# Expert-FFN tile loop with data-dependent tail tiles, per-call DMA semaphores, reordered fill phase and a merged softmax reciprocal

A Trainium2 kernel in raw Bass, reviewed for correctness before it was run.

## The reference

~~~python
import numpy as np
import jax
import jax.numpy as jnp
def _softmax(x, axis=-1):
    return jax.nn.softmax(x, axis=axis)
def _gelu(x):
    return jax.nn.gelu(x, approximate=True)
def _silu(x):
    return jax.nn.silu(x)
def _sigmoid(x):
    return jax.nn.sigmoid(x)
def _layernorm(x, axis=-1, eps=1e-05):
    m = jnp.mean(x, axis=axis, keepdims=True)
    v = jnp.var(x, axis=axis, keepdims=True)
    return (x - m) / jnp.sqrt(v + eps)
def _scatter_add(tgt, idx, src, axis=0):
    return tgt.at[idx].add(src)
def _segment_sum(src, seg, n):
    return jax.ops.segment_sum(src, seg, n)
kernel_name = 'mk_macaron_d1_jaxref_r4_ead143'
def setup_inputs(seed: int=0):
    np.random.seed(seed)
    _w = jnp.asarray
    def _L0_attn_setup():
        import jax, jax.numpy as jnp
        import numpy as np
        B, T, D, H = (1, 1024, 256, 16)
        HD = D // H
        W_LOCAL = 64
        N_GLOBAL = 64
        key = jax.random.key(seed)
        ks = jax.random.split(key, 7)
        s = 0.02
        return {'hidden_states': jax.random.normal(ks[0], (B, T, D), dtype=jnp.float32), 'Wqkv': jax.random.normal(ks[1], (D, 3 * D), dtype=jnp.float32) * s, 'bqkv': jnp.zeros((3 * D,), dtype=jnp.float32), 'Wout': jax.random.normal(ks[2], (D, D), dtype=jnp.float32) * s, 'bout': jnp.zeros((D,), dtype=jnp.float32), 'Wg': jax.random.normal(ks[3], (D, 1), dtype=jnp.float32) * s, 'bg': jnp.zeros((1,), dtype=jnp.float32)}
    _L0_attn_in = _L0_attn_setup()
    def _L0_ffn_setup():
        import jax, jax.numpy as jnp
        import numpy as np
        import math
        EMBED_DIM = 256
        FFN_DIM = 1024
        N_EXPERTS = 8
        TOP_K = 2
        CAP_FACTOR = 1.25
        key = jax.random.key(seed)
        k0, k1, k2, k3 = jax.random.split(key, 4)
        B, S = (4, 512)
        x = jax.random.normal(k0, (B, S, EMBED_DIM), dtype=jnp.float32)
        Wr = jax.random.normal(k1, (EMBED_DIM, N_EXPERTS), dtype=jnp.float32) * 0.02
        W1 = jax.random.normal(k2, (N_EXPERTS, EMBED_DIM, FFN_DIM), dtype=jnp.float32) * 0.02
        W2 = jax.random.normal(k3, (N_EXPERTS, FFN_DIM, EMBED_DIM), dtype=jnp.float32) * 0.02
        return {'x': x, 'Wr': Wr, 'W1': W1, 'W2': W2}
    _L0_ffn_in = _L0_ffn_setup()
    _d = {'L0_attn_hidden_states': _L0_attn_in['hidden_states'], 'L0_attn_Wqkv': _L0_attn_in['Wqkv'], 'L0_attn_bqkv': _L0_attn_in['bqkv'], 'L0_attn_Wout': _L0_attn_in['Wout'], 'L0_attn_bout': _L0_attn_in['bout'], 'L0_attn_Wg': _L0_attn_in['Wg'], 'L0_attn_bg': _L0_attn_in['bg'], 'L0_ffn_Wr': _L0_ffn_in['Wr'], 'L0_ffn_W1': _L0_ffn_in['W1'], 'L0_ffn_W2': _L0_ffn_in['W2']}
    _x0 = _d['L0_attn_hidden_states']
    _d['L0_attn_hidden_states'] = jax.random.normal(jax.random.fold_in(jax.random.key(seed), 1), (4, 2048, 256), dtype=_x0.dtype)
    del _x0
    return _d
def reference(L0_attn_hidden_states, L0_attn_Wqkv, L0_attn_bqkv, L0_attn_Wout, L0_attn_bout, L0_attn_Wg, L0_attn_bg, L0_ffn_Wr, L0_ffn_W1, L0_ffn_W2):
    def _L0_attn_ref(hidden_states, Wqkv, bqkv, Wout, bout, Wg, bg):
        import jax, jax.numpy as jnp
        import numpy as np
        B, T, D, H = (1, 1024, 256, 16)
        HD = D // H
        W_LOCAL = 64
        N_GLOBAL = 64
        b, t, d = hidden_states.shape
        scale = 1.0 / jnp.sqrt(jnp.asarray(HD, hidden_states.dtype))
        qkv = hidden_states @ Wqkv + bqkv
        q, k, v = jnp.split(qkv, 3, axis=-1)
        q, k, v = (x.reshape(b, t, H, HD).transpose(0, 2, 1, 3) for x in (q, k, v))
        idx = jnp.arange(t)
        local_mask = jnp.abs(idx[None, :] - idx[:, None]) <= W_LOCAL
        scores = jnp.einsum('bhqd,bhkd->bhqk', q, k) * scale
        scores = jnp.where(local_mask[None, None], scores, -jnp.inf)
        attn_local = jnp.einsum('bhqk,bhkd->bhqd', jax.nn.softmax(scores, axis=-1), v)
        ng = min(N_GLOBAL, t)
        k_g = k[:, :, :ng, :]
        v_g = v[:, :, :ng, :]
        scores_g = jnp.einsum('bhqd,bhgd->bhqg', q, k_g) * scale
        attn_global = jnp.einsum('bhqg,bhgd->bhqd', jax.nn.softmax(scores_g, axis=-1), v_g)
        gate = jax.nn.sigmoid(hidden_states @ Wg + bg).reshape(b, 1, t, 1)
        out = (1.0 - gate) * attn_local + gate * attn_global
        out = out.transpose(0, 2, 1, 3).reshape(b, t, d)
        return out @ Wout + bout
    def _L0_ffn_ref(x, Wr, W1, W2):
        import jax, jax.numpy as jnp
        import numpy as np
        import math
        EMBED_DIM = 256
        FFN_DIM = 1024
        N_EXPERTS = 8
        TOP_K = 2
        CAP_FACTOR = 1.25
        B, S, D = x.shape
        t = B * S
        xf = x.reshape(t, D)
        probs = jax.nn.softmax(xf.astype(jnp.float32) @ Wr, axis=-1)
        topk_probs, topk_experts = jax.lax.top_k(probs, TOP_K)
        cap = max(math.ceil(t * TOP_K * CAP_FACTOR / N_EXPERTS), 1)
        y = jnp.zeros_like(xf)
        for e in range(N_EXPERTS):
            mask = topk_experts == e
            gate = jnp.sum(jnp.where(mask, topk_probs, 0.0), axis=-1)
            has = jnp.any(mask, axis=-1)
            g_masked = jnp.where(has, gate, -jnp.inf)
            vals, idx = jax.lax.top_k(g_masked, cap)
            g = jnp.where(jnp.isfinite(vals), vals, 0.0)
            xe = xf[idx]
            h = jax.nn.relu(xe @ W1[e]) @ W2[e]
            y = y.at[idx].add(g[:, None] * h)
        return y.reshape(B, S, D)
    x = L0_attn_hidden_states
    x = x + 0.5 * _L0_ffn_ref(_layernorm(x, axis=-1), L0_ffn_Wr, L0_ffn_W1, L0_ffn_W2)
    x = x + _L0_attn_ref(_layernorm(x, axis=-1), L0_attn_Wqkv, L0_attn_bqkv, L0_attn_Wout, L0_attn_bout, L0_attn_Wg, L0_attn_bg)
    x = x + 0.5 * _L0_ffn_ref(_layernorm(x, axis=-1), L0_ffn_Wr, L0_ffn_W1, L0_ffn_W2)
    return x
_drawn_inputs = setup_inputs
def setup_inputs(seed=0):
    import zlib
    import numpy as np
    out = dict(_drawn_inputs(seed))
    spreads = {'L0_attn_bqkv': (0.0, 0.1), 'L0_attn_bout': (0.0, 0.1)}
    factors = {'L0_attn_Wqkv': 6.934, 'L0_attn_Wg': 8.0}
    for name, (base, spread) in spreads.items():
        noise = np.random.default_rng([zlib.crc32(name.encode()), seed]).standard_normal(out[name].shape)
        drawn = base * np.exp(spread * noise) if base else spread * noise
        out[name] = jnp.asarray(drawn.astype(out[name].dtype))
    for name, factor in factors.items():
        out[name] = (out[name] * factor).astype(out[name].dtype)
    return out
~~~

## The kernel before

This version passed the check below.

Parts that the change does not touch are left out, as marked.

~~~python
import concourse.bass as bass
from concourse import mybir
from contextlib import ExitStack
FP32, FP16, BF16, I32 = mybir.dt.float32, mybir.dt.float16, mybir.dt.bfloat16, mybir.dt.int32
ALU = mybir.AluOpType
ACT = mybir.ActivationFunctionType
AX = mybir.AxisListType
P = 128
BATCH, SEQ, D = 4, 2048, 256
TOK = BATCH * SEQ
HEADS, HD = 16, 16
PAIRS = HEADS // 2
WINDOW = 64
N_GLOBAL = 64
EXPERTS, FFN, TOP_K = 8, 1024, 2
CAP = -(-TOK * TOP_K * 5 // (4 * EXPERTS))
EPS = 1e-5
KD = D // P
KF = FFN // P
GROUP = 4
GTOK = GROUP * P
GROUPS = TOK // GTOK
SLOTS = 256
HALVES = SLOTS // P
TILES = (TOK * TOP_K + EXPERTS * (SLOTS - 1)) // SLOTS
LIST_PAD = EXPERTS * TOK
SEQP = SEQ + 2 * WINDOW
QT = 64
SPAN = 4 * QT
SPAN_K = SPAN + 2 * WINDOW
SPANS = TOK // SPAN
LOCAL = QT + 2 * WINDOW
KEYS = LOCAL + N_GLOBAL
VW = 2 * (HD + 1)
VROW = PAIRS * 2 * VW
W_FFN = 32.0
W_ATT = 4.0
GATE_SCALE = 0.5 / (W_FFN * W_FFN)
SCORE_SCALE = HD ** -0.5 / (W_ATT * W_ATT)
PAD_Q, PAD_K = 60000.0, -60000.0
MASKED = -1e30
class Memory:
# ... lines 43 to 45 left out
    def sb(self, name, shape, dt=FP32):
        return self.ctx.enter_context(self.nc.sbuf_tensor(f"{self.phase}_{name}", shape, dt))
    def ps(self, name, shape=(P, 512), dt=FP32):
        return self.ctx.enter_context(self.nc.psum_tensor(f"{self.phase}_{name}", list(shape), dt))
    def sem(self, name):
        s = self.ctx.enter_context(self.nc.semaphore(f"{self.phase}_{name}"))
        self.semaphores.append(s)
        return s
    def lasting_sem(self, name):
        return self.ctx.enter_context(self.nc.semaphore(name))
class Chain:
    def __init__(self, eng, sem, base=0):
        self.eng, self.sem, self.base, self.n = eng, sem, base, 0
    def __call__(self, ins):
        self.n += 1
        ins.then_inc(self.sem, 1)
        self.eng.wait_ge(self.sem, self.base + self.n)
def clear_semaphores(nc):
    with nc.Block() as block:
        @block.gpsimd
        def _(pool):
# ... lines 67 to 69 left out
def constants(m):
    c = {}
    c["ident"] = m.sb("ident", [P, P])
    c["ident16"] = m.sb("ident16", [P, P], BF16)
    c["before"] = m.sb("before", [P, P], BF16)
    c["ones16"] = m.sb("ones16", [P, P], BF16)
    c["mask"] = m.sb("mask", [P, 2, KEYS], BF16)
    c["first"] = m.sb("first", [P, EXPERTS])
    c["base"] = m.sb("base", [P, EXPERTS])
    c["token"] = m.sb("token", [P, GROUP])
    c["power"] = m.sb("power", [P, GROUP])
    c["count"] = m.sb("count", [P, EXPERTS])
    c["start_of"] = m.sb("start_of", [1, TILES], I32)
    c["expert_of"] = m.sb("expert_of", [1, TILES], I32)
    c["list_out"] = [[m.lasting_sem(f"list_out{b}{n}") for n in range(2 * GROUP)] for b in range(2)]
    c["x_in"] = [[m.lasting_sem(f"x_in{b}{h}") for h in range(HALVES)] for b in range(2)]
    c["added"] = [[m.lasting_sem(f"added{b}{h}") for h in range(HALVES)] for b in range(2)]
    c["v_in"] = [m.lasting_sem(f"v_in{b}") for b in range(2)]
    c["stored"] = [m.lasting_sem(f"stored{b}") for b in range(2)]
    c["w1"] = m.sb("w1", [P, EXPERTS, 2, KD * FFN], FP16)
    c["w2"] = m.sb("w2", [P, EXPERTS, 2, KF * D], FP16)
    return c
FILL_LINKS = 19
def fill_phase(nc, ctx, c, scratch):
    m = Memory(nc, ctx, "fill")
    zeros = m.sb("zeros", [P, 4 * VROW], FP16)
    empty = m.sb("empty", [P, 512, 2], I32)
    padk = m.sb("padk", [P, 2 * WINDOW], FP16)
    pool_done, filled = m.sem("pool_done"), m.sem("filled")
    zero32 = zeros[:, 0:2 * D].bitcast(FP32)
    with nc.Block() as block:
        @block.gpsimd
        def _(pool):
            link = Chain(pool, pool_done)
            for t in (c["ident"], c["ident16"]):
                link(pool.memset(t[:, :], 0.0))
                link(pool.affine_select(out=t[:, :], in_=t[:, :], compare_op=ALU.not_equal, fill=1.0,
                                        base=0, pattern=[[-1, P]], channel_multiplier=1))
            link(pool.memset(c["before"][:, :], 1.0))
            link(pool.affine_select(out=c["before"][:, :], in_=c["before"][:, :], compare_op=ALU.is_gt,
                                    fill=0.0, base=0, pattern=[[1, P]], channel_multiplier=-1))
            link(pool.memset(c["ones16"][:, :], 1.0))
            link(pool.memset(c["mask"][:, :, :], 0.0))
            for half in (0, QT):
                local = c["mask"][half:half + QT, :, 0:LOCAL]
                link(pool.affine_select(out=local, in_=local, compare_op=ALU.is_ge, fill=MASKED,
                                        base=0, pattern=[[0, 2], [1, LOCAL]], channel_multiplier=-1))
                link(pool.affine_select(out=local, in_=local, compare_op=ALU.is_ge, fill=MASKED,
                                        base=2 * WINDOW, pattern=[[0, 2], [-1, LOCAL]],
                                        channel_multiplier=1))
            for t, base, step in ((c["first"], EXPERTS, -1), (c["base"], 0, TOK)):
                link(pool.iota(t[:, :], pattern=[[step, EXPERTS]], base=base, channel_multiplier=0,
                               allow_small_or_imprecise_dtypes=True))
            link(pool.memset(c["power"][:, :], -0.5))
            link(pool.memset(empty[:, :, :], 0))
            link(pool.iota(empty[:, :, 0], pattern=[[0, 512 // SLOTS], [1, SLOTS]], base=TOK,
                           channel_multiplier=0))
            link(pool.memset(zeros[:, :], 0.0))
            link(pool.memset(padk[:, :], PAD_K))
            assert link.n == FILL_LINKS, link.n
        @block.sync
        def _(sp):
            sp.wait_ge(pool_done, FILL_LINKS)
            n = 0
            for name in ("list1", "list2"):
                sp.dma_start(scratch[name][0:LIST_PAD, :].rearrange("(p s) e -> p s e", p=P),
                             empty[:, :, :]).then_inc(filled, 16)
                sp.dma_start(scratch[name][LIST_PAD:LIST_PAD + SLOTS, :].rearrange("(p s) e -> p s e", p=1),
                             empty[0:1, 0:SLOTS, :]).then_inc(filled, 16)
                n += 2
            for name in ("xn1", "acc1", "xn2", "acc2"):
                for h in range(HALVES):
                    sp.dma_start(scratch[name][TOK + h * P:TOK + (h + 1) * P, :], zero32).then_inc(filled, 16)
                    n += 1
            ks = scratch["ks"].rearrange("(r p) (b t) -> r p b t", p=P, b=BATCH)
            zk = zeros[:, 0:BATCH * WINDOW].rearrange("p (b t) -> p b t", b=BATCH)
            for side in (0, SEQP - WINDOW):
                for r in range(2 * D // P):
# ... lines 148 to 150 left out
                sp.dma_start(vs[side:side + WINDOW, :, :],
                             zeros[0:WINDOW, :].rearrange("p (b n) -> p b n", b=BATCH)).then_inc(filled, 16)
                sp.dma_start(scratch["padk"][0:1, side:side + WINDOW], padk[0:1, 0:WINDOW]).then_inc(filled, 16)
                n += 2
            sp.dma_start(scratch["padk"][0:1, WINDOW:WINDOW + SEQ].rearrange("a (p s) -> (a p) s", p=16),
                         zeros[0:16, 0:SEQ // 16]).then_inc(filled, 16)
            n += 1
            sp.wait_ge(filled, 16 * n)
def group_turn(i, s):
    return i + s // 2, s % 2
def group_exists(i, s):
    return s >= 0 and (not isinstance(i, int) or 2 * i + s < GROUPS)
def group_steps(eng, ahead, step):
    for s in range(-ahead, 0):
        step(0, s)
    with eng.Fori(0, GROUPS // 2 - 2) as i:
        for s in range(2):
            step(i, s)
    for s in range(4):
        step(GROUPS // 2 - 2 + s // 2, s % 2)
CHOOSE_LINKS, ENTER_LINKS = 12, 4
def router_phase(nc, ctx, c, scratch, which, x_src, weights):
# ... lines 173 to 217 left out
    else:
# ... lines 219 to 230 left out
        WOUT_LOADS = 2 * PAIRS + 1
# ... lines 232 to 234 left out
    with nc.Block() as block:
        @block.sync
        def _(sp):
            sp.dma_start(wr[:, :, :], weights["wr"].rearrange("(k p) e -> p k e", p=P)).then_inc(wr_in, 16)
            if not first_time:
                for k in two:
                    for j in range(PAIRS):
                        sp.dma_start(wout32[j * HD:(j + 1) * HD, k, :],
                                     weights["wout"][(2 * j + k) * HD:(2 * j + k + 1) * HD, :]).then_inc(wout_in, 16)
                sp.dma_start(bout32[:, :], weights["bout"].unsqueeze(0)).then_inc(wout_in, 16)
            def store(i, s):
# ... lines 246 to 249 left out
            def load(i, s):
                i, b = group_turn(i, s)
                sp.wait_ge(x_out[b], 16 * i)
                sp.dma_start(x[b][:, :, :], group(x_src, 2 * i + b)).then_inc(x_in[b], 16)
            def load_attention(i, s):
                i, b = group_turn(i, s)
# ... lines 256 to 278 left out
        def _(pool):
# ... lines 280 to 287 left out
            def send(i, s):
# ... lines 289 to 291 left out
                for k in two:
                    for j in range(GROUP):
                        pool.indirect_dma_start(
                            out=list_d[:, :],
                            out_offset=bass.IndirectOffsetOnAxis(ap=slot_i[b][:, k, j:j + 1], axis=0),
                            in_=entry[b][:, k, j, :], in_offset=None).then_inc(list_out[b][k * GROUP + j], 16)
            def step(i, s):
                if group_exists(i, s + 3):
# ... lines 300 to 427 left out
        def _(dve):
            dve.wait_ge(start, 1 if first_time else 2)
            dve.tensor_copy(run[:, :], c["base"][:, :]).then_inc(counted, 1)
            dve.wait_ge(counted, 1)
            if not first_time:
# ... lines 433 to 446 left out
            def add_projection(i, s):
                i, b = group_turn(i, s)
                dve.wait_ge(projected[b], i + 1)
                dve.wait_ge(x_in[b], 16 * i + 16)
                for h in range(GROUP // 2):
                    rows = x[b][:, 2 * h:2 * h + 2, :].rearrange("p j d -> p (j d)")
                    ins = dve.scalar_tensor_tensor(rows, psP[h][:, :], 1.0 / W_ATT, rows, ALU.mult, ALU.add)
                ins.then_inc(x_ready[b], 1)
            def statistics(i, s):
                i, b = group_turn(i, s)
                if first_time:
                    dve.wait_ge(x_in[b], 16 * i + 16)
                else:
                    dve.wait_ge(x_ready[b], i + 1)
# ... lines 461 to 468 left out
                dve.wait_ge(mean_ready[b], i + 1)
                dve.tensor_scalar(ve[b][:, :], mv[b][:, :, 1], EPS, None, ALU.add).then_inc(ve_ready[b], 1)
            def shifts(i, s):
                i, b = group_turn(i, s)
# ... lines 473 to 551 left out
            group_steps(dve, 4, step)
            dve.tensor_tensor(c["count"][:, :], run[:, :], c["base"][:, :], ALU.subtract).then_inc(counted, 1)
            dve.wait_ge(counted, 2)
SEARCH_BITS = 31
SEARCH_LINKS = 5
def table_phase(nc, ctx, c, scratch, which, cap=CAP):
# ... lines 558 to 570 left out
    S = TOK * EXPERTS // P
# ... lines 572 to 592 left out
    with nc.Block() as block:
        @block.gpsimd
        def _(pool):
# ... lines 596 to 599 left out
            for t, least in ((same, 0), (earlier, 1)):
                v = t[:, :].rearrange("p (e r) -> p e r", r=P // EXPERTS)
                link(pool.memset(t[:, :], 1.0))
                link(pool.affine_select(out=v, in_=v, compare_op=ALU.is_ge, fill=0.0, base=0,
                                        pattern=[[-(P // EXPERTS), EXPERTS], [0, P // EXPERTS]],
                                        channel_multiplier=1))
                end = P // EXPERTS - 1 if least == 0 else -1
                link(pool.affine_select(out=v, in_=v, compare_op=ALU.is_ge, fill=0.0, base=end,
                                        pattern=[[P // EXPERTS, EXPERTS], [least, P // EXPERTS]],
                                        channel_multiplier=-1))
            link(pool.memset(one_row[:, :], 1.0))
            link(pool.memset(one_i[:, :], 1))
            assert link.n == pool_links, link.n
        @block.vector
        def _(dve):
# ... lines 615 to 617 left out
            link(dve.tensor_reduce(most[:, :], count, AX.X, ALU.max))
            link(dve.tensor_scalar(over_cap[:, :], most[:, :], float(cap), None, ALU.is_gt))
            link(dve.tensor_scalar(counts_i[:, :], count, float(SLOTS - 1), None, ALU.add))
            link(dve.tensor_scalar(counts_i[:, :], counts_i[:, :], SLOTS.bit_length() - 1, None,
                                   ALU.arith_shift_right))
            link(dve.tensor_copy(tiles_of[:, :], counts_i[:, :]))
# ... lines 624 to 626 left out
            for e in range(EXPERTS - 1):
                link(dve.tensor_scalar(step[:, :], tile[:, :], last[:, e:e + 1], None, ALU.is_ge))
                link(dve.tensor_tensor(expert[:, :], expert[:, :], step[:, :], ALU.add))
                link(dve.scalar_tensor_tensor(begin[:, :], step[:, :], tiles_of[:, e:e + 1], begin[:, :],
                                              ALU.mult, ALU.add))
            link(dve.tensor_tensor(begin[:, :], tile[:, :], begin[:, :], ALU.subtract))
            link(dve.tensor_scalar(begin[:, :], begin[:, :], float(SLOTS), float(-LIST_PAD), ALU.mult, ALU.add))
            link(dve.scalar_tensor_tensor(begin[:, :], expert[:, :], float(TOK), begin[:, :], ALU.mult, ALU.add))
            link(dve.tensor_scalar(live[:, :], tile[:, :], last[:, EXPERTS - 1:EXPERTS], None, ALU.is_lt))
            link(dve.tensor_tensor(begin[:, :], begin[:, :], live[:, :], ALU.mult))
            link(dve.tensor_scalar(c["start_of"][:, :], begin[:, :], float(LIST_PAD), None, ALU.add))
            link(dve.tensor_copy(c["expert_of"][:, :], expert[:, :]))
            dve.sem_inc(tables_done, 1)
            flag = dve.value_load(over_cap[0:1, 0:1], min_val=0, max_val=1)
            with dve.If(flag > 0):
                s = Chain(dve, search)
                dve.wait_ge(entries_in, 16)
                s(dve.tensor_copy(gates[:, :], entries[:, :, 1].bitcast(FP32)))
                s(dve.memset(floor_i[:, :], 0))
                s(dve.memset(bit[:, :], 1 << (SEARCH_BITS - 1)))
                with dve.Fori(0, SEARCH_BITS) as i:
                    t = Chain(dve, search, 3 + i * SEARCH_LINKS)
                    t(dve.tensor_tensor(guess[:, :], floor_i[:, :], bit[:, :], ALU.bitwise_or))
                    dve.tensor_scalar(above[:, :], gates[:, :], guess[:, :].bitcast(FP32), None, ALU.is_ge, ALU.add,
                                      accum_out=in_row[:, 0:1]).then_inc(rows_ready, 1)
                    dve.wait_ge(sums_ready, i + 1)
# ... lines 653 to 655 left out
                    t(dve.tensor_tensor(bit[:, :], bit[:, :], one_i[:, :], ALU.logical_shift_right))
                    assert t.n == SEARCH_LINKS
                s = Chain(dve, search, 3 + SEARCH_BITS * SEARCH_LINKS)
                level = floor_i[:, :].bitcast(FP32)
                s(dve.tensor_scalar(above[:, :], gates[:, :], level, None, ALU.is_gt, ALU.add,
                                    accum_out=in_row[:, 0:1]))
                s(dve.tensor_scalar(equal[:, :], gates[:, :], level, None, ALU.is_equal, ALU.add,
                                    accum_out=in_row[:, 1:2]))
                dve.sem_inc(rows_ready, 1)
# ... lines 665 to 673 left out
        def _(pe):
            pe.wait_ge(tables_done, 1)
            flag = pe.value_load(over_cap[0:1, 0:1], min_val=0, max_val=1)
            with pe.If(flag > 0):
                with pe.Fori(0, SEARCH_BITS) as i:
                    pe.wait_ge(rows_ready, i + 1)
                    pe.matmul(ps[:, 0:1], same[:, :], in_row[:, 0:1], start=True, stop=True).then_inc(sums_ready, 1)
# ... lines 681 to 684 left out
        def _(sp):
            sp.wait_ge(tables_done, 1)
            flag = sp.value_load(over_cap[0:1, 0:1], min_val=0, max_val=1)
            with sp.If(flag > 0):
                sp.dma_start(entries[:, :, :], lists).then_inc(entries_in, 16)
                sp.wait_ge(gates_done, 1)
                sp.dma_start(lists, entries[:, :, :]).then_inc(entries_out, 16)
                sp.wait_ge(entries_out, 16)
def ffn_phase(nc, ctx, c, scratch, which):
    m = Memory(nc, ctx, f"ffn{which}")
    xn_d, acc_d, list_d = scratch[f"xn{which}"], scratch[f"acc{which}"], scratch[f"list{which}"]
    two = range(2)
    PAIRS_F = KF // 2
    wanted = [m.sb(f"wanted{b}", [P, HALVES, 2], I32) for b in two]
    entry = [m.sb(f"entry{b}", [P, HALVES, 2], I32) for b in two]
    x = [m.sb(f"x{b}", [P, HALVES, D]) for b in two]
    xT = [[m.sb(f"xT{b}{h}", [P, KD, SLOTS], FP16) for h in two] for b in two]
    hT = [[m.sb(f"hT{b}{h}", [P, KF, SLOTS], FP16) for h in two] for b in two]
    y = [m.sb(f"y{b}", [P, HALVES, D]) for b in two]
    psT = m.ps("psT")
    psH = [m.ps(f"psH{f}") for f in range(PAIRS_F)]
    psY = [m.ps(f"psY{b}") for b in two]
    def both(name):
        return [m.sem(f"{name}{b}") for b in two]
    wanted_in = both("wanted_in")
    entry_in, turned, xT_hi, xT_lo = both("entry_in"), both("turned"), both("xT_hi"), both("xT_lo")
    summed, y_ready = both("summed"), both("y_ready")
    x_in, added = c["x_in"], c["added"]
    tiles_of_buffer = [(TILES + 1 - b) // 2 for b in two]
    base = [16 * n * (which - 1) for n in tiles_of_buffer]
    hidden = [m.sem(f"hidden{f}") for f in range(PAIRS_F)]
    h_hi = [m.sem(f"h_hi{f}") for f in range(PAIRS_F)]
    h_lo = [m.sem(f"h_lo{f}") for f in range(PAIRS_F)]
    turns = (TILES - 3) // 2
    assert TILES == 2 * turns + 3
    def tile_loop(eng, body):
        with eng.Fori(0, turns) as i:
            for b in two:
                body(2 * i + b, i, b)
        for n in range(2 * turns, TILES):
            body(n, n // 2, n % 2)
    def follows(n, by):
        return not isinstance(n, int) or n + by < TILES
    with nc.Block() as block:
        @block.sync
        def _(sp):
            def load_entries(dst, n, done):
                start = sp.value_load(c["start_of"][0:1, bass.ds(n, 1)], min_val=0, max_val=LIST_PAD)
                sp.dma_start(dst[:, :, :],
                             list_d[bass.ds(start, SLOTS), :].rearrange("(h p) e -> p h e", p=P)).then_inc(done, 16)
            def tile(n, i, b):
                if follows(n, 2):
                    for h in two:
                        sp.wait_ge(x_in[b][h], base[b] + 16 * i + 16)
                    load_entries(wanted[b], n + 2, wanted_in[b])
                for h in two:
                    sp.wait_ge(added[b][h], base[b] + 16 * i)
                load_entries(entry[b], n, entry_in[b])
            for b in two:
                load_entries(wanted[b], b, wanted_in[b])
            tile_loop(sp, tile)
        @block.gpsimd
        def _(pool):
            def gather(i, b):
                pool.wait_ge(wanted_in[b], 16 * i + 16)
                pool.wait_ge(turned[b], i)
                pool.nop(nofuse=True)
                for h in two:
                    pool.indirect_dma_start(
                        out=x[b][:, h, :], out_offset=None, in_=xn_d[:, :],
                        in_offset=bass.IndirectOffsetOnAxis(ap=wanted[b][:, h, 0:1], axis=0)
                    ).then_inc(x_in[b][h], 16)
            def tile(n, i, b):
                if follows(n, 2):
                    gather(i + 1, b)
                pool.wait_ge(y_ready[b], i + 1)
                pool.wait_ge(entry_in[b], 16 * i + 16)
                for h in two:
                    pool.wait_ge(added[1 - b][h], base[1 - b] + 16 * (i + b))
                pool.nop(nofuse=True)
                for h in two:
                    pool.indirect_dma_start(
                        out=acc_d[:, :], in_=y[b][:, h, :], in_offset=None, compute_op=ALU.add,
                        out_offset=bass.IndirectOffsetOnAxis(ap=entry[b][:, h, 0:1], axis=0)
                    ).then_inc(added[b][h], 16)
            for b in two:
                gather(0, b)
            tile_loop(pool, tile)
            for b in two:
                for h in two:
                    pool.wait_ge(added[b][h], base[b] + 16 * tiles_of_buffer[b])
        @block.tensor
        def _(pe):
            def turn_tokens(i, b):
                for h in two:
                    pe.wait_ge(x_in[b][h], base[b] + 16 * i + 16)
                pe.wait_ge(xT_hi[1 - b], i + b)
                pe.wait_ge(xT_lo[1 - b], i + b)
                for k in range(KD):
                    for h in two:
                        ins = pe.transpose(psT[:, k * SLOTS + h * P:k * SLOTS + (h + 1) * P],
                                           x[b][:, h, k * P:(k + 1) * P], c["ident"][:, :])
                ins.then_inc(turned[b], 1)
            def tile(n, i, b):
                e = pe.value_load(c["expert_of"][0:1, bass.ds(n, 1)], min_val=0, max_val=EXPERTS - 1)
                w1 = c["w1"][:, bass.ds(e, 1), :, :].rearrange("p a h n -> p (a h) n")
                w2 = c["w2"][:, bass.ds(e, 1), :, :].rearrange("p a h n -> p (a h) n")
                terms = ((0, 0), (0, 1), (1, 0))
                pe.wait_ge(xT_hi[b], i + 1)
                pe.wait_ge(xT_lo[b], i + 1)
                for f2 in range(PAIRS_F):
                    pe.wait_ge(h_hi[f2], n)
                    pe.wait_ge(h_lo[f2], n)
                    for f in two:
                        col = (2 * f2 + f) * P
                        for k in range(KD):
                            for wh, xh in terms:
                                ins = pe.matmul(psH[f2][:, f * SLOTS:(f + 1) * SLOTS],
                                                w1[:, wh, k * FFN + col:k * FFN + col + P], xT[b][xh][:, k, :],
                                                start=(k == 0 and (wh, xh) == terms[0]),
# ... lines 805 to 820 left out
            turn_tokens(0, 0)
            tile_loop(pe, tile)
        @block.scalar
        def _(act):
            def tokens_hi(i, b):
                act.wait_ge(turned[b], i + 1)
                act.activation(xT[b][0][:, :, :].rearrange("p k n -> p (k n)"), psT[:, :],
                               ACT.Copy).then_inc(xT_hi[b], 1)
            def tile(n, i, b):
                for f2 in range(PAIRS_F):
                    act.wait_ge(hidden[f2], n + 1)
                    act.activation(hT[b][0][:, 2 * f2:2 * f2 + 2, :].rearrange("p f n -> p (f n)"),
                                   psH[f2][:, :], ACT.Relu).then_inc(h_hi[f2], 1)
                if follows(n, 1):
                    tokens_hi(i + b, 1 - b)
                act.wait_ge(summed[b], i + 1)
                act.wait_ge(entry_in[b], 16 * i + 16)
                for h in two:
                    act.wait_ge(added[b][h], base[b] + 16 * i)
                for h in two:
                    ins = act.activation(y[b][:, h, :], psY[b][:, h * D:(h + 1) * D], ACT.Copy,
                                         scale=entry[b][:, h, 1:2].bitcast(FP32))
                ins.then_inc(y_ready[b], 1)
            tokens_hi(0, 0)
            tile_loop(act, tile)
        @block.vector
        def _(dve):
            def tokens_lo(i, b):
                dve.wait_ge(xT_hi[b], i + 1)
                dve.tensor_tensor(xT[b][1][:, :, :].rearrange("p k n -> p (k n)"), psT[:, :],
                                  xT[b][0][:, :, :].rearrange("p k n -> p (k n)"),
                                  ALU.subtract).then_inc(xT_lo[b], 1)
            def tile(n, i, b):
                for f2 in range(PAIRS_F):
                    dve.wait_ge(h_hi[f2], n + 1)
# ... lines 856 to 861 left out
            tokens_lo(0, 0)
            tile_loop(dve, tile)
def qkv_phase(nc, ctx, c, scratch, weights):
    m = Memory(nc, ctx, "qkv")
    two = range(2)
    NG = 3 * D + 1
# ... lines 868 to 904 left out
    with nc.Block() as block:
        @block.sync
        def _(sp):
# ... lines 908 to 914 left out
            def load(i, s):
                i, b = group_turn(i, s)
                sp.wait_ge(xn_ready[b], i)
                sp.dma_start(x[b][:, :, :], group(scratch["acc1"], 2 * i + b)).then_inc(x_in[b], 16)
            def store(i, s):
                i, b = group_turn(i, s)
                tok = 2 * GTOK * i + GTOK * b
                padded = tok + 2 * WINDOW * (i // (SEQ // GTOK // 2)) + WINDOW
                for half in two:
                    rows = scratch["qs" if half == 0 else "ks"].rearrange("(h r p) t -> r p h t", h=2, p=P)
                    first = tok if half == 0 else padded
                    for r in range(KD):
                        n = 2 * half + r
                        sp.wait_ge(qk_hi[n % 2], 4 * i + 2 * b + n // 2 + 1)
                        sp.wait_ge(qk_lo[n % 2], 4 * i + 2 * b + n // 2 + 1)
                        sp.dma_start(rows[r][:, :, bass.ds(first, GTOK)], qk[b][:, n, :, :]).then_inc(qk_out[b], 16)
                sp.wait_ge(v_rows[b], i + 1)
                sp.dma_start(scratch["vs"][bass.ds(padded, GTOK), :].rearrange("(j p) n -> p j n", p=P),
# ... lines 933 to 941 left out
            for b in two:
                sp.wait_ge(qk_out[b], 64 * turns)
                sp.wait_ge(v_out[b], 16 * turns)
                sp.wait_ge(gate_out[b], 16 * turns)
        @block.gpsimd
        def _(pool):
# ... lines 948 to 1071 left out
        def _(dve):
# ... lines 1073 to 1079 left out
            def statistics(i, s):
                i, b = group_turn(i, s)
                dve.wait_ge(x_in[b], 16 * i + 16)
                for j in range(GROUP):
                    ins = dve.bn_stats(stats[b][:, j, :], x[b][:, j, :])
                ins.then_inc(stats_ready[b], 1)
            def variance(i, s):
# ... lines 1087 to 1092 left out
                dve.wait_ge(mean_ready[b], i + 1)
                dve.tensor_scalar(ve[b][:, :], mv[b][:, :, 1], EPS, None, ALU.add).then_inc(ve_ready[b], 1)
            def shifts(i, s):
                i, b = group_turn(i, s)
# ... lines 1097 to 1119 left out
            def gates(i, s):
                i, b = group_turn(i, s)
                dve.wait_ge(exp_ready[b], i + 1)
                dve.wait_ge(gate_out[b], 16 * i)
                dve.tensor_scalar(z[b][:, :], z[b][:, :], 1.0, None, ALU.add).then_inc(z_ready[b], 1)
                dve.wait_ge(z_ready[b], i + 1)
                dve.reciprocal(gate[b][:, :, 1], z[b][:, :]).then_inc(gate_there[b], 1)
                dve.wait_ge(gate_there[b], i + 1)
                dve.tensor_scalar(gate[b][:, :, 0], gate[b][:, :, 1], -1.0, 1.0,
# ... lines 1129 to 1147 left out
def attention_phase(nc, ctx, c, scratch):
    m = Memory(nc, ctx, "att")
    two, four = range(2), range(4)
    TILES_S = SPAN // QT
    DUOS_S = TILES_S * PAIRS // 2
    BODY = 2 * DUOS_S
    TURNS = SPANS // 2
    AHEAD = 6
    PARTS = 3
# ... lines 1157 to 1183 left out
    QK_LOADS = 2 * PARTS * (TILES_S + 2) + 4
    V_LOADS = TILES_S + 2
# ... lines 1186 to 1193 left out
    def places(i, b):
        batch = i // (SEQ // SPAN // 2)
        tok = 2 * SPAN * i + SPAN * b
        return (tok, tok + 2 * WINDOW * batch, 2 * SPAN * (i % (SEQ // SPAN // 2)) + SPAN * b,
                SEQP * batch + WINDOW)
    def steps(eng, step):
        for s in range(-AHEAD, 0):
            step(0, s)
# ... lines 1202 to 1206 left out
    with nc.Block() as block:
        @block.gpsimd
        def _(pool):
# ... lines 1210 to 1216 left out
            def load_values(i, b):
                _, first, _, global_keys = places(i, b)
                vs = scratch["vs"]
                for t in range(TILES_S):
                    pool.dma_start(v0[b][:, t, :], vs[bass.ds(first + QT * t, P), :]).then_inc(v_in[b], 16)
                pool.dma_start(v1[b][0:QT, :, 0, :],
                               vs[bass.ds(first + P, SPAN), :].rearrange("(t p) n -> p t n", p=QT)).then_inc(v_in[b], 16)
                pool.dma_start(v1[b][QT:P, :, 1, :],
                               vs[bass.ds(global_keys, N_GLOBAL), :].unsqueeze(1).to_broadcast(
                                   [N_GLOBAL, TILES_S, VROW])).then_inc(v_in[b], 16)
            def outputs(i, b):
                pool.wait_ge(stored[b], 32 * i)
                for t in range(TILES_S):
                    for half in two:
                        pool.wait_ge(taken[half], TILES_S * (2 * i + b) + t + 1)
                        pool.tensor_tensor(out[b][:, t, half, :, :], parts[half][:, :, 0, :],
                                           parts[half][:, :, 1, :], ALU.add).then_inc(added[half], 1)
                pool.wait_ge(added[1], TILES_S * (2 * i + b + 1))
                pool.nop(nofuse=True)
                for a in two:
# ... lines 1237 to 1251 left out
        def _(sp):
# ... lines 1253 to 1256 left out
            def load(i, b):
                tok, first, at, global_keys = places(i, b)
                n = 0
                for a in two:
                    for part, (qh, kh) in enumerate(((0, 0), (0, 1), (1, 0))):
                        r0 = QT * a + HD * part
                        for t in range(TILES_S):
                            sp.dma_start(q[b][r0:r0 + HD, :, t, a, :],
                                         qs[qh, a][:, :, bass.ds(tok + QT * t, QT)]).then_inc(qk_in[b], 16)
                        sp.dma_start(k[b][r0:r0 + HD, :, 0:SPAN_K], ks[kh, a][:, :, bass.ds(first, SPAN_K)]
                                     ).then_inc(qk_in[b], 16)
# ... lines 1268 to 1292 left out
        def _(pe):
# ... lines 1294 to 1319 left out
            def values(i, s):
# ... lines 1321 to 1328 left out
                for u in two:
# ... lines 1330 to 1336 left out
                    for ph, vh in terms:
                        col = (2 * (r + u) + vh) * VW
                        ins = pe.matmul(o[:, 0:VW], probT[b][ph][:, u, 0, :], v0[sb][:, t, col:col + VW],
                                        start=False, stop=True, skip_group_check=True)
                ins.then_inc(used[b], 1)
            def step(i, s):
                if exists(i, s + 6):
# ... lines 1344 to 1350 left out
        def _(act):
            def high(i, s):
                i, s = duo(i, s)
                b = s % 2
                act.wait_ge(turned[b], use(i, s, 2) + 1)
                act.wait_ge(used[b], use(i, s, 2))
                act.activation(probT[b][0][:, :, :, :].rearrange("p u k n -> p (u k n)"),
                               psT[b][:, :, :, :].rearrange("p u k n -> p (u k n)"), ACT.Copy).then_inc(p_hi[b], 1)
# ... lines 1359 to 1374 left out
            for b in two:
                for a in two:
                    ins = act.activation(q[b][:, :, :, a, :].rearrange("p r t n -> p (r t) n"),
                                         pad_rows[:, a:a + 1].unsqueeze(2).to_broadcast([P, PAIRS * TILES_S, QT]),
                                         ACT.Copy)
                ins.then_inc(q_cleared, 1)
            steps(act, step)
        @block.vector
        def _(dve):
# ... lines 1384 to 1392 left out
            def negate(i, s):
                i, s = duo(i, s)
                bank, n = s % 4, use(i, s, 4)
                dve.wait_ge(reduced[bank], n + 1)
                dve.tensor_scalar(shift[bank][:, :, :], most[bank][:, :, :], -SCORE_SCALE, None,
                                  ALU.mult).then_inc(maxed[bank], 1)
            def low(i, s):
# ... lines 1400 to 1402 left out
                dve.tensor_tensor(probT[b][1][:, :, :, :].rearrange("p u k n -> p (u k n)"),
                                  psT[b][:, :, :, :].rearrange("p u k n -> p (u k n)"),
                                  probT[b][0][:, :, :, :].rearrange("p u k n -> p (u k n)"),
                                  ALU.subtract).then_inc(p_lo[b], 1)
            def bank_of(i, s):
                i, s = duo(i, s)
                b = s // 2 % 2
                return where(s)[0], where(s)[1], b, use(i, s, 4), psO[b][:, 0:8 * VW].rearrange(
                    "p (u g n) -> p u g n", u=4, g=2)
            def invert(i, s):
                sb, t, b, n, sums = bank_of(i, s)
                dve.wait_ge(used[1], 2 * n + b + 1)
                for a in two:
                    rows = slice(QT * a, QT * a + QT)
                    ins = dve.reciprocal(share[b][rows, :, :], sums[rows, :, :, (HD + 1) * a + HD])
                ins.then_inc(inverted[b], 1)
            def weigh(i, s):
                sb, t, b, n, sums = bank_of(i, s)
                dve.wait_ge(inverted[b], n + 1)
                dve.tensor_tensor(share[b][:, :, :], share[b][:, :, :],
                                  gate[sb][:, t, :].unsqueeze(1).to_broadcast([P, 4, 2]),
                                  ALU.mult).then_inc(shared[b], 1)
            def outputs(i, s):
                sb, t, b, n, sums = bank_of(i, s)
                dve.wait_ge(shared[b], n + 1)
                dve.wait_ge(added[b], n)
                for a in two:
                    rows = slice(QT * a, QT * a + QT)
                    ins = dve.tensor_tensor(parts[b][rows, :, :, :], sums[rows, :, :, (HD + 1) * a:(HD + 1) * a + HD],
                                            share[b][rows, :, :].unsqueeze(3).to_broadcast([QT, 4, 2, HD]), ALU.mult)
                ins.then_inc(taken[b], 1)
            def step(i, s):
# ... lines 1435 to 1448 left out
def copy_phase(nc, ctx, scratch, out):
    m = Memory(nc, ctx, "copy")
    copied = m.sem("copied")
    PIECES = 8
    rows = TOK // PIECES
    with nc.Block() as block:
        @block.sync
        def _(sp):
# ... lines 1457 to 1461 left out
def macaron(nc, x, wqkv, bqkv, wout, bout, wg, bg, wr, w1, w2, out):
    scratch = {}
    def dram(name, shape, dt=FP32):
        scratch[name] = nc.dram_tensor(f"scratch_{name}", shape, dt, kind="Internal").ap()
# ... lines 1466 to 1493 left out
_INS = ["L0_attn_hidden_states", "L0_attn_Wqkv", "L0_attn_bqkv", "L0_attn_Wout", "L0_attn_bout", "L0_attn_Wg",
        "L0_attn_bg", "L0_ffn_Wr", "L0_ffn_W1", "L0_ffn_W2"]
def kernel(**inputs):
# ... lines 1497 to 1501 left out
    for name in _INS:
        a = np.ascontiguousarray(inputs[name])
        arrays[f"in_{name}"] = a
        args.append(nc.dram_tensor(f"in_{name}", a.shape, mybir.dt.from_np(a.dtype), kind="ExternalInput").ap())
    out = nc.dram_tensor("out", (BATCH, SEQ, D), FP32, kind="ExternalOutput").ap()
# ... lines 1507 to 1510 left out
~~~

## The change

The expert FFN reserves 71 tiles for the worst padding, but 64 are always needed and the rest depend on routing. The table phase now publishes an `in_use` flag per tile. Every engine runs 64 tiles in its loop and guards each of the last seven with `If(used > 0)`, and each FFN call gets its own gather and scatter semaphores because their final counts now depend on the data. The fill phase builds its DMA sources first so that the DRAM fills start earlier, and attention takes all softmax denominators from one ones column with a single reciprocal.

~~~diff
--- before.py
+++ after.py
@@ -22,8 +22,9 @@
 GROUPS = TOK // GTOK
 SLOTS = 256
 HALVES = SLOTS // P
 TILES = (TOK * TOP_K + EXPERTS * (SLOTS - 1)) // SLOTS
+FULL_TILES = TOK * TOP_K // SLOTS
 LIST_PAD = EXPERTS * TOK
 SEQP = SEQ + 2 * WINDOW
 QT = 64
 SPAN = 4 * QT
@@ -80,17 +81,19 @@
     c["power"] = m.sb("power", [P, GROUP])
     c["count"] = m.sb("count", [P, EXPERTS])
     c["start_of"] = m.sb("start_of", [1, TILES], I32)
     c["expert_of"] = m.sb("expert_of", [1, TILES], I32)
+    c["in_use"] = m.sb("in_use", [1, TILES], I32)
     c["list_out"] = [[m.lasting_sem(f"list_out{b}{n}") for n in range(2 * GROUP)] for b in range(2)]
-    c["x_in"] = [[m.lasting_sem(f"x_in{b}{h}") for h in range(HALVES)] for b in range(2)]
-    c["added"] = [[m.lasting_sem(f"added{b}{h}") for h in range(HALVES)] for b in range(2)]
+    for w in (1, 2):
+        for name in (f"x_in{w}", f"added{w}"):
+            c[name] = [[m.lasting_sem(f"{name}_{b}{h}") for h in range(HALVES)] for b in range(2)]
     c["v_in"] = [m.lasting_sem(f"v_in{b}") for b in range(2)]
     c["stored"] = [m.lasting_sem(f"stored{b}") for b in range(2)]
     c["w1"] = m.sb("w1", [P, EXPERTS, 2, KD * FFN], FP16)
     c["w2"] = m.sb("w2", [P, EXPERTS, 2, KF * D], FP16)
     return c
-FILL_LINKS = 19
+FILL_LINKS = 4
 def fill_phase(nc, ctx, c, scratch):
     m = Memory(nc, ctx, "fill")
     zeros = m.sb("zeros", [P, 4 * VROW], FP16)
     empty = m.sb("empty", [P, 512, 2], I32)
@@ -100,8 +103,14 @@
     with nc.Block() as block:
         @block.gpsimd
         def _(pool):
             link = Chain(pool, pool_done)
+            link(pool.memset(empty[:, :, :], 0))
+            link(pool.iota(empty[:, :, 0], pattern=[[0, 512 // SLOTS], [1, SLOTS]], base=TOK,
+                           channel_multiplier=0))
+            link(pool.memset(zeros[:, :], 0.0))
+            link(pool.memset(padk[:, :], PAD_K))
+            assert link.n == FILL_LINKS, link.n
             for t in (c["ident"], c["ident16"]):
                 link(pool.memset(t[:, :], 0.0))
                 link(pool.affine_select(out=t[:, :], in_=t[:, :], compare_op=ALU.not_equal, fill=1.0,
                                         base=0, pattern=[[-1, P]], channel_multiplier=1))
@@ -120,14 +129,8 @@
             for t, base, step in ((c["first"], EXPERTS, -1), (c["base"], 0, TOK)):
                 link(pool.iota(t[:, :], pattern=[[step, EXPERTS]], base=base, channel_multiplier=0,
                                allow_small_or_imprecise_dtypes=True))
             link(pool.memset(c["power"][:, :], -0.5))
-            link(pool.memset(empty[:, :, :], 0))
-            link(pool.iota(empty[:, :, 0], pattern=[[0, 512 // SLOTS], [1, SLOTS]], base=TOK,
-                           channel_multiplier=0))
-            link(pool.memset(zeros[:, :], 0.0))
-            link(pool.memset(padk[:, :], PAD_K))
-            assert link.n == FILL_LINKS, link.n
         @block.sync
         def _(sp):
             sp.wait_ge(pool_done, FILL_LINKS)
             n = 0
@@ -635,8 +638,9 @@
             link(dve.tensor_scalar(live[:, :], tile[:, :], last[:, EXPERTS - 1:EXPERTS], None, ALU.is_lt))
             link(dve.tensor_tensor(begin[:, :], begin[:, :], live[:, :], ALU.mult))
             link(dve.tensor_scalar(c["start_of"][:, :], begin[:, :], float(LIST_PAD), None, ALU.add))
             link(dve.tensor_copy(c["expert_of"][:, :], expert[:, :]))
+            link(dve.tensor_copy(c["in_use"][:, :], live[:, :]))
             dve.sem_inc(tables_done, 1)
             flag = dve.value_load(over_cap[0:1, 0:1], min_val=0, max_val=1)
             with dve.If(flag > 0):
                 s = Chain(dve, search)
@@ -708,22 +712,22 @@
         return [m.sem(f"{name}{b}") for b in two]
     wanted_in = both("wanted_in")
     entry_in, turned, xT_hi, xT_lo = both("entry_in"), both("turned"), both("xT_hi"), both("xT_lo")
     summed, y_ready = both("summed"), both("y_ready")
-    x_in, added = c["x_in"], c["added"]
-    tiles_of_buffer = [(TILES + 1 - b) // 2 for b in two]
-    base = [16 * n * (which - 1) for n in tiles_of_buffer]
+    x_in, added = c[f"x_in{which}"], c[f"added{which}"]
     hidden = [m.sem(f"hidden{f}") for f in range(PAIRS_F)]
     h_hi = [m.sem(f"h_hi{f}") for f in range(PAIRS_F)]
     h_lo = [m.sem(f"h_lo{f}") for f in range(PAIRS_F)]
-    turns = (TILES - 3) // 2
-    assert TILES == 2 * turns + 3
-    def tile_loop(eng, body):
-        with eng.Fori(0, turns) as i:
+    def tile_loop(eng, body, between=None):
+        with eng.Fori(0, FULL_TILES // 2) as i:
             for b in two:
                 body(2 * i + b, i, b)
-        for n in range(2 * turns, TILES):
-            body(n, n // 2, n % 2)
+        if between is not None:
+            between()
+        for n in range(FULL_TILES, TILES):
+            used = eng.value_load(c["in_use"][0:1, n:n + 1], min_val=0, max_val=1)
+            with eng.If(used > 0):
+                body(n, n // 2, n % 2)
     def follows(n, by):
         return not isinstance(n, int) or n + by < TILES
     with nc.Block() as block:
         @block.sync
@@ -734,12 +738,12 @@
                              list_d[bass.ds(start, SLOTS), :].rearrange("(h p) e -> p h e", p=P)).then_inc(done, 16)
             def tile(n, i, b):
                 if follows(n, 2):
                     for h in two:
-                        sp.wait_ge(x_in[b][h], base[b] + 16 * i + 16)
+                        sp.wait_ge(x_in[b][h], 16 * i + 16)
                     load_entries(wanted[b], n + 2, wanted_in[b])
                 for h in two:
-                    sp.wait_ge(added[b][h], base[b] + 16 * i)
+                    sp.wait_ge(added[b][h], 16 * i)
                 load_entries(entry[b], n, entry_in[b])
             for b in two:
                 load_entries(wanted[b], b, wanted_in[b])
             tile_loop(sp, tile)
@@ -759,26 +763,32 @@
                     gather(i + 1, b)
                 pool.wait_ge(y_ready[b], i + 1)
                 pool.wait_ge(entry_in[b], 16 * i + 16)
                 for h in two:
-                    pool.wait_ge(added[1 - b][h], base[1 - b] + 16 * (i + b))
+                    pool.wait_ge(added[1 - b][h], 16 * (i + b))
                 pool.nop(nofuse=True)
                 for h in two:
                     pool.indirect_dma_start(
                         out=acc_d[:, :], in_=y[b][:, h, :], in_offset=None, compute_op=ALU.add,
                         out_offset=bass.IndirectOffsetOnAxis(ap=entry[b][:, h, 0:1], axis=0)
                     ).then_inc(added[b][h], 16)
+                if isinstance(n, int):
+                    landed(n)
+            def landed(n):
+                for t in (n - 1, n):
+                    for h in two:
+                        pool.wait_ge(added[t % 2][h], 16 * (t // 2 + 1))
+                for t in range(n + 1, min(n + 3, TILES)):
+                    for h in two:
+                        pool.wait_ge(x_in[t % 2][h], 16 * (t // 2 + 1))
             for b in two:
                 gather(0, b)
-            tile_loop(pool, tile)
-            for b in two:
-                for h in two:
-                    pool.wait_ge(added[b][h], base[b] + 16 * tiles_of_buffer[b])
+            tile_loop(pool, tile, lambda: landed(FULL_TILES - 1))
         @block.tensor
         def _(pe):
             def turn_tokens(i, b):
                 for h in two:
-                    pe.wait_ge(x_in[b][h], base[b] + 16 * i + 16)
+                    pe.wait_ge(x_in[b][h], 16 * i + 16)
                 pe.wait_ge(xT_hi[1 - b], i + b)
                 pe.wait_ge(xT_lo[1 - b], i + b)
                 for k in range(KD):
                     for h in two:
@@ -835,9 +845,9 @@
                     tokens_hi(i + b, 1 - b)
                 act.wait_ge(summed[b], i + 1)
                 act.wait_ge(entry_in[b], 16 * i + 16)
                 for h in two:
-                    act.wait_ge(added[b][h], base[b] + 16 * i)
+                    act.wait_ge(added[b][h], 16 * i)
                 for h in two:
                     ins = act.activation(y[b][:, h, :], psY[b][:, h * D:(h + 1) * D], ACT.Copy,
                                          scale=entry[b][:, h, 1:2].bitcast(FP32))
                 ins.then_inc(y_ready[b], 1)
@@ -1411,12 +1421,9 @@
                     "p (u g n) -> p u g n", u=4, g=2)
             def invert(i, s):
                 sb, t, b, n, sums = bank_of(i, s)
                 dve.wait_ge(used[1], 2 * n + b + 1)
-                for a in two:
-                    rows = slice(QT * a, QT * a + QT)
-                    ins = dve.reciprocal(share[b][rows, :, :], sums[rows, :, :, (HD + 1) * a + HD])
-                ins.then_inc(inverted[b], 1)
+                dve.reciprocal(share[b][:, :, :], sums[:, :, :, HD]).then_inc(inverted[b], 1)
             def weigh(i, s):
                 sb, t, b, n, sums = bank_of(i, s)
                 dve.wait_ge(inverted[b], n + 1)
                 dve.tensor_tensor(share[b][:, :, :], share[b][:, :, :],
~~~

## The check

The check is the build for the chip, then a run in the instruction-level simulator with its race detector on. The run must end, and the outputs must be finite and agree with the reference within bounds. The ways it can end:

A. it passes
B. a data race: two accesses to the same memory (SBUF, PSUM or DRAM) that nothing orders, a PSUM bank conflict among them
C. a semaphore race: a wait that different increments can meet, or an increment or clear that is not ordered with a wait and can change what the wait sees
D. deadlock or hang: instructions wait on each other for ever, whether the build finds the cycle, the simulator stops, or the run times out
E. NaN or inf turns up in an output or on the way
F. wrong values: finite, but they differ from the reference by more than the check allows
G. a read of memory that was never written or still holds another tile's data, or an access out of bounds
H. the build refuses the kernel: no space, an operand or instruction that the hardware rules do not allow, or a check of the builder such as low-precision accumulation
I. the chip stops the program with an error

## The review, before the run

**Tile counts.** `TILES` = (16384 + 2040) // 256 = 71 and `FULL_TILES` = 64. The sum of ceil(count/256) over experts is at least 64, so the unconditional tiles are always live. `live` is `tile < last[7]`, so the live tiles form a prefix. All five engines read the same word of `in_use` and take the same branches. The DVE writes it through `link` before `tables_done`, a block before any reader.

**Prefetch across the loop edge.** In the `Fori`, `follows` is always true. The furthest prefetch is n + 2 = 65, inside the table. A dead tile has `start_of` = `LIST_PAD`, whose entries name rows TOK to TOK+255, which the fill phase zeroed. Prefetching a dead tile therefore reads defined data.

**Gather counts.** `x_in[b]` receives `gather(0, b)` plus 32 loop gathers, 33·16 = 528. `landed(63)` asks for tiles 64 and 65, both 16·33 = 528. Tile 64 gathers tile 66, and `landed(64)` asks 528 on buffer 1 and 544 on buffer 0. Tile 69 gathers nothing and waits for tile 70, 16·36 = 576. For tile 70 the range is empty. No wait exceeds what was issued.

**Scatter counts.** After the loop `added[0]` and `added[1]` reach 512, which `landed(63)` asks. Each live tail tile waits for its own and the preceding scatter. Thus `acc_d` is complete at whichever tile the phase stops. `added[1 - b]` against `16 * (i + b)` still serialises read-modify-write scatters.

**Other DMAs.** The last `wanted` load is consumed by `gather`, which waits `wanted_in`. Every `entry` load is waited by Pool and ACT in the same tile. No DMA is in flight at the phase end.

**Lasting semaphores.** The old `base` needed a fixed count after call one. With a variable tail that would be wrong, but `c[f"x_in{which}"]` and `c[f"added{which}"]` start from zero in each call. This adds eight semaphores, which the visible phases leave ample room for.

**Doubtful place: a dead tile's turned tokens.** If tile T is dead, tile T-1 has still run `turn_tokens`, `tokens_hi` and `tokens_lo` for T. `turned` is met by ACT and `xT_hi` by the DVE. The last `xT_lo` increment is met by nobody, because PE would wait for it only inside tile T. Previously every final increment had a waiter. Safety now rests on the barrier that ends the block, before `clear_semaphores` and before SBUF and PSUM are reused. If that barrier drains each engine, the write and the increment are complete; the Trainium skill's page on PSUM says a drain waits for an idle engine. The explicit `dve.wait_ge(counted, 2)` in the router shows the author did not always lean on that. This deserves the least trust.

**Deadlock.** `landed` waits only on DMAs that Pool has already issued. `gather(i + 1, b)` needs `turned[b]` = i + 1, which PE produces during tile n-1. No cycle appears.

**Fill phase.** The four moved links produce `empty`, `zeros` and `padk`, exactly the DMA sources. `wait_ge(pool_done, 4)` can be met only by the fourth chained increment. The later links write constants the DMAs do not touch, and each is waited by Pool.

**Reciprocal.** Each pair's 34 columns hold two heads of 16 values, each with a ones column, at 16 and 33. The matmul writes all 34 columns on all 128 partitions. On rows 64 to 127, column 16 is the row's probabilities times the same ones, so it equals column 33. `share[b]` and `sums[:, :, :, HD]` are both [P, 4, 2]. `inverted` still rises once per call, after the same `used[1]` wait.

**Build.** Every engine now has seven `value_load` and `If` pairs, and SP unrolls more register loads. The DVE, PE and SP already use this form in the table phase; Pool and ACT `If` is not visible earlier. `in_use` costs 284 bytes on a partition.

Chances: A 0.77, B 0.04, C 0.06, D 0.03, E 0.01, F 0.02, G 0.01, H 0.05, I 0.01.
Forecast: A.

## The result

The version passed the check.

## Why

The result shows only that the version passed. How many tail tiles were live in the run is not shown, so the skipped-tile paths below rest on counting the code, not on a run that isolates them.

**Per-call semaphores.** `x_in, added = c[f"x_in{which}"], c[f"added{which}"]` lets every wait start from zero. This matters because the finishing counts now depend on routing.

The slip would have been to keep the old shared semaphores with `base`. With 64 live tiles, the first call leaves `x_in[0]` at 33·16 = 528, and the second call's `gather(0, 0)` raises it to 544. `base[0]` is 16·36 = 576, so in tile 0 SP would wait for 592. The load of `wanted` for tile 2 comes after that wait in SP's code. Pool, in its own tile 0, waits in `gather(1, 0)` for that load before it can raise `x_in[0]` again. SP would wait for Pool and Pool for SP, for ever (not run).

**DMAs in flight at the end.** `landed` closes each possible stopping place.
- After the loop, it waits for both `added` buffers at 512 and for the gathers of tiles 64 and 65 at 528.
- In tail tile n, it waits for the scatters of n−1 and n and for the gathers of n+1 and n+2, cut at `min(n + 3, TILES)`.
- Every awaited DMA has already been issued by Pool, so no wait asks too much.

Without the `x_in` part, a gather for a skipped tile could be left with no wait of its own in the phase's code. Without the `added` part, no wait in the phase's code would cover the last scatter into `acc_d` (neither run).

**The same branch on every engine.** `in_use` is written before `dve.sem_inc(tables_done, 1)`, and all five engines read the same word. `live` compares the tile number with the last expert's end, so the live tiles form a prefix. The total is at least 64 and at most 71. The prefix is needed because waits such as `pe.wait_ge(h_hi[f2], n)` count every earlier tile; a gap would leave them short.

**Prefetch of a dead tile.** `start_of` becomes `LIST_PAD`. Its entries name rows from TOK on, and the fill phase zeroes those rows of `xn1` and `xn2`. The reads are defined and in bounds.

**Fill order.** The first four links write `empty`, `zeros` and `padk`, which are the sources of SP's DMAs. Pool waits for each link before the next, so `sp.wait_ge(pool_done, FILL_LINKS)` at 4 can be met only by those four. Lowering the number without moving the links would have failed `assert link.n == FILL_LINKS` at build, since 19 links precede it in the old order; without that assert it would have released SP before the sources were written (neither run).

**One reciprocal.** The matmul writes all 34 columns on all partitions. If both heads carry a ones column, columns 16 and 33 hold the same row sum. `outputs` still selects values per head with `(HD + 1) * a:(HD + 1) * a + HD`; merging that too would have taken the wrong head's values on rows 64 to 127 (not run). The lines that write the ones are left out; the pass agrees with this reading.

**Not settled.** The last work for a skipped tile, such as a final `xT_lo` increment, appears to rely on the end of the block. The lines of PE's and DVE's `tile` that would call `turn_tokens` and `tokens_lo` are left out.

## On a chip

The simulator pass leaves open whether, on a chip, the end of the block holds back reuse of SBUF and PSUM until the unconsumed work for a skipped tile has finished; nothing shown tests that. The accumulating scatters depend on completion waits, since the Trainium skill's page on DMA says another write landing inside an accumulate is lost; the code provides them between tiles through `pool.wait_ge(added[1 - b][h], 16 * (i + b))`. The two halves of one tile have no wait between them and rest on naming different rows.

## The review in hindsight

The forecast was right. The deciding step was counting gathers and scatters at the loop's end and at tail tiles 64, 69 and 70: 528 at the loop's end, 544 after tile 64, 576 for tile 70. The same count at the other tail tiles shows that `landed` never asks for more than Pool has issued and leaves no gather or scatter in flight. The review also saw that variable final counts make the old `base` wrong, and that the split by call removes the need for it.

Two statements were firmer than their support. "T-1 has still run `turn_tokens`, `tokens_hi` and `tokens_lo` for T" is visible only for `tokens_hi`; the other two calls sit in lines left out. "each with a ones column" also rests on lines left out, though the old index `(HD + 1) * a + HD` makes it very likely.

The place given least trust, the unmet `xT_lo` increment, caused no failure in the run, if it occurred there. The run does not tell whether the block's end orders it or whether all 71 tiles were live.

## What to carry to other kernels

When a fixed trip count becomes data-dependent, recount every semaphore at each place where the loop can stop, and look for waits that assumed the old final value, above all on semaphores that outlive the phase. Prefetches for a trip that may be skipped need their completion accounted for and defined data to read. Check that all engines branch on one published flag and that the live trips form a prefix when waits count earlier trips.
